# A change to a kernel

A Trainium2 kernel in raw Bass. Each change is traced through the code before it is run; then its result is given, and at the end why.

## The inputs

The reference program's inputs, by name, type and shape:

~~~text
x: float32 [2, 2048, 512]
ctx_1024: float32 [2, 154, 512]
mask_Bx1xSxS2_ik1: int32 [2, 1, 2048, 154]
L0_attn_w_qkv: float32 [1536, 512]
L0_attn_b_qkv: float32 [1536]
L0_attn_w_o: float32 [512, 512]
L0_attn_b_o: float32 [512]
L0_xattn_W_q: float32 [512, 512]
L0_xattn_b_q: float32 [512]
L0_xattn_W_k: float32 [512, 512]
L0_xattn_b_k: float32 [512]
L0_xattn_W_v: float32 [512, 512]
L0_xattn_b_v: float32 [512]
L0_xattn_W_o: float32 [512, 512]
L0_xattn_b_o: float32 [512]
L0_ffn_W_r: float32 [512, 512]
L0_ffn_W_k: float32 [512, 512]
L0_ffn_W_v: float32 [512, 512]
L0_ffn_mu_r: float32 [512]
L0_ffn_mu_k: float32 [512]
~~~

## The kernel

This version passes the check below. Parts that the changes do not touch are left out, as marked.

~~~python
import numpy as np
import concourse.bass as bass
from concourse import mybir
from concourse.alu_op_type import AluOpType as ALU
F32 = mybir.dt.float32
F32R = mybir.dt.float32r
I32 = mybir.dt.int32
ACT = mybir.ActivationFunctionType
P = 128
B, S, D = 2, 2048, 512
KT = D // P
CTX = 154
HEADS, DK = 16, D // 16
HPG = P // DK
HG = HEADS // HPG
GK = HPG * CTX
SELF_DH = 64
GT = 256
TPG = GT // P
NG = B * S // GT
GPB = NG // B
RING = 4
V_TILES = -(-B * CTX // P)
UNITS = HG * TPG
EPS = 1e-5
SCALE = float(DK) ** -0.5
NEG = -float(2.0 ** 100)
HUGE = 3.0e38
COLS = ("self_bq", "self_bv", "cross_bq", "cross_bk", "mu_r", "mu_k")
LATE_WEIGHTS = ("cross_wo", "ffn_wk", "ffn_wr", "ffn_wv")
ROWS = ("self_bk", "self_bv_row", "self_bo", "cross_bv", "cross_bo")
class Flag:
    def __init__(self, nc, ctx, name, per=1, step=1):
        self.sem, self.per, self.step = ctx.enter_context(nc.semaphore(name)), per, step
        self.up = (self.sem, step)
    def at(self, n, k=None):
        return self.sem, (n * self.per + (self.per if k is None else k)) * self.step
class Map:
    def __init__(self, nc):
        self.nc, self.at, self.end = nc, -(-nc.sbuf_base // 32) * 32, nc.sbuf_usable_end
        self.spots = {}
    def place(self, name, shape, dtype=F32):
        size = 4 * int(np.prod(shape[1:]))
        t = self.nc.alloc_sbuf_tensor_at(name, list(shape), dtype, offset=self.at)
        self.spots[name] = self.at
        self.at += -(-size // 32) * 32
        assert self.at <= self.end, (name, self.at, self.end)
        return t
    def pair(self, name, shape):
        return self.place(name + "_hi", shape, F32R), self.place(name + "_lo", shape, F32R)
    def shared(self, name, shape, dtype=F32):
        return self.nc.alloc_sbuf_tensor_at(name, list(shape), dtype, offset=self.at)
    def over(self, spot, name, shape, plus=0, dtype=F32):
        return self.nc.alloc_sbuf_tensor_at(name, list(shape), dtype, offset=self.spots[spot] + plus)
    def raw_pair(self, name, shape):
        hi = self.place(name + "_hi", shape, F32R)
        raw = self.shared(name + "_raw", shape)
        return raw, hi, self.place(name + "_lo", shape, F32R)
def f32(ap):
    return ap.bitcast(F32)
def three_pass(pe, out, sta, mov, first=True, last=True):
    pe.matmul(out, sta[0], mov[0], start=first, stop=False, skip_group_check=True)
    pe.matmul(out, sta[0], mov[1], start=False, stop=False, skip_group_check=True)
    return pe.matmul(out, sta[1], mov[0], start=False, stop=last, skip_group_check=True)
def lower_blocks():
    return [(i, j) for i in range(KT) for j in range(i) if j * P < min(i * P, D - 2 * P)]
def head_blocks():
    for q in range(KT):
        for h in range(2):
            yield q, slice(h * SELF_DH, (h + 1) * SELF_DH), slice(q * P + h * SELF_DH, q * P + (h + 1) * SELF_DH)
def prologue(nc, io, mem, banks, weights, kv, m_in, xt, x_ring, place, fold_in):
# ... lines 72 to 84 left out
    TILES = B * S // P
    HALF = TILES // B
# ... lines 87 to 93 left out
        row = b * CTX
# ... lines 95 to 108 left out
        flag = lambda name, per=1, step=1: Flag(nc, ctx, name, per, step)
# ... lines 110 to 126 left out
        def sp_program(sp):
            def load(j):
                if j >= RING:
                    sp.wait_ge(*split_lo.at(j - RING))
                    sp.wait_ge(*summed.at(j - RING))
                sp.dma_start(x_in[j % RING][:], io["x_rows"][j * P:(j + 1) * P, :]).then_inc(*x_here[j % RING].up)
            for j in range(RING):
                load(j)
            sp.dma_start(ctx_t[:], wide("ctx_cols")).then_inc(*ctx_in.up)
            sp.dma_start(w_v[:], wide("cross_wv")).then_inc(*wv_in.up)
            sp.dma_start(w_k[:], wide("cross_wk")).then_inc(*wk_in.up)
            sp.dma_start(bv_row[:], io["rows"][3:4, :].broadcast_to([P, D])).then_inc(*bv_in.up)
            sp.dma_start(col_sb[:], io["cols"]).then_inc(*cols_in.up)
            for j in range(RING, 3 * RING):
                load(j)
            sp.wait_ge(*v_sum.at(0))
            sp.wait_ge(*zeroed.at(0))
            for dst, src in placements:
                sp.dma_start(dst, src).then_inc(*placed.up)
            for j in range(3 * RING, TILES):
                load(j)
            sp.wait_ge(*gram_mm.at(TILES - 1))
            sp.wait_ge(*split_lo.at(TILES - 1))
            sp.wait_ge(*summed.at(TILES - 1))
            sp.dma_start(xt_in[:], wide("x_cols")[:, :, 0:GT]).then_inc(*xt_here.up)
            sp.wait_ge(*placed.at(0))
        def act_program(act):
            def high(*tiles):
                for j in tiles:
                    act.wait_ge(*x_here[j % RING].at(j // RING))
                    if j >= RING:
                        act.wait_ge(*gram_mm.at(j - RING))
                    act.activation(x_hi[j % RING][:], x_in[j % RING][:], ACT.Copy).then_inc(*split_hi.up)
            def weight_high(i):
                raw, hi, _ = weights[early[i]]
                act.wait_ge(*w_here[early[i]].at(0))
                act.activation(hi[:], raw[:], ACT.Copy).then_inc(*w_high.up)
            def take_sums(b):
                act.wait_ge(*gram_mm.at((b + 1) * HALF - 1))
                for i in range(1, KT, 2):
                    c0 = min(i * P, D - 2 * P)
                    act.activation(g[b][:, i, c0:D], gram[b][i][:, c0:D], ACT.Copy).then_inc(*g_act.up)
            high(0, 1, 2, 3, 4, 5, 6, 7)
            for name in early:
                act.dma_start(weights[name][0][:], wide(name)).then_inc(*w_here[name].up)
            for name in ("self_wv", "self_wk", "self_wo", "self_wq"):
                act.dma_start(f[name][:], wide(name)).then_inc(*fold_in.up)
            for r, name in enumerate(("self_bk", "self_bv", "self_bo")):
                act.dma_start(f[name][:], io["rows"][r:r + 1, :].broadcast_to([P, D])).then_inc(*fold_in.up)
            act.wait_ge(*cols_in.at(0))
            for m in range(KT):
                act.wait_ge(*k_mm.at(0, m + 1))
                act.activation(kt[:, m, :], gram[1][(m - 1) % KT][:, 0:B * CTX], ACT.Identity,
                               bias=bk[:, m:m + 1]).then_inc(*k_ok.up)
            high(*range(8, 19))
            take_sums(0)
            high(19, 20, 21, 22, 23)
            for i in range(len(early)):
                weight_high(i)
                high(2 * i + 24, 2 * i + 25)
            for q in range(KT):
                act.wait_ge(*u_mm.at(0, q + 1))
                act.activation(g[0][:, q, :], u_bank[q][:], ACT.Copy).then_inc(*u_ok.up)
            take_sums(1)
            act.wait_ge(*xt_here.at(0))
            act.activation(xt_hi[:], xt_in[:], ACT.Copy).then_inc(*xt_high.up)
            for i in range(KT):
                act.wait_ge(*m_mm.at(0, i + 1))
                act.activation(t[0][:, i, :], m_bank[i][:], ACT.Copy).then_inc(*m_out.up)
                act.wait_ge(*m_eye.at(0, i + 1))
                act.activation(m_hi[:, i, :], t[0][:, i, :], ACT.Copy).then_inc(*m_high.up)
        def dve_program(dve):
            def low(*tiles):
                for j in tiles:
                    dve.wait_ge(*split_hi.at(j))
                    if j >= RING:
                        dve.wait_ge(*gram_mm.at(j - RING))
                    i = j % RING
                    dve.tensor_tensor(x_lo[i][:], x_in[i][:], f32(x_hi[i][:]), ALU.subtract).then_inc(*split_lo.up)
            def weight_low(i):
                raw, hi, lo = weights[early[i]]
                dve.wait_ge(*w_high.at(i))
                dve.tensor_tensor(lo[:], raw[:], f32(hi[:]), ALU.subtract).then_inc(*w_low.up)
            def take_sums(b):
                dve.wait_ge(*gram_mm.at((b + 1) * HALF - 1))
                for i in range(0, KT, 2):
                    c0 = min(i * P, D - 2 * P)
                    dve.tensor_copy(g[b][:, i, c0:D], gram[b][i][:, c0:D]).then_inc(*g_dve.up)
            def take_mirror(b):
                dve.wait_ge(*s_mm.at(b))
                dve.tensor_copy(f["s_col"][:, b, :], s_bank[b][:, 0:KT]).then_inc(*s_ok.up)
                dve.wait_ge(*mirror_mm.at(b))
                for n, (i, j) in enumerate(lower):
                    dve.tensor_copy(g[b][:, i, j * P:(j + 1) * P],
                                    mirror_bank[b][n // KT][:, n % KT * P:(n % KT + 1) * P]).then_inc(*g_whole.up)
            def take_t(*parts):
                for i in parts:
                    dve.wait_ge(*t_mm.at(0, i + 1))
                    dve.scalar_tensor_tensor(t[0][:, i, :], f["self_bv"][:], f["s_col"][:, 0, i:i + 1], t_bank[i][:],
                                             ALU.mult, ALU.add).then_inc(*t_ok.up)
# ... lines 227 to 273 left out
        def pool_program(pool):
            pool.memset(ident[:], 0.0).then_inc(*made.up)
            pool.memset(x_sum[:], 0.0).then_inc(*made.up)
            pool.wait_ge(*made.at(1))
            pool.affine_select(out=ident[:], in_=ident[:], compare_op=ALU.not_equal, fill=1.0, base=0,
                               pattern=[[-1, P]], channel_multiplier=1)
            def add(j):
                b = j // HALF
                pool.wait_ge(*x_here[j % RING].at(j // RING))
                if j:
                    pool.wait_ge(*summed.at(j - 1))
                pool.tensor_tensor(x_sum[:, b, :], x_sum[:, b, :], x_in[j % RING][:], ALU.add).then_inc(*summed.up)
            for j in range(RING):
                add(j)
            pool.memset(ones[:], 1.0).then_inc(*zeroed.up)
            pool.memset(v_rest[:], 0.0).then_inc(*zeroed.up)
            for j in range(RING, 2 * RING):
                add(j)
            pool.wait_ge(*k_mm.at(0))
            pool.wait_ge(*v_sum.at(0))
            for b in range(B):
                m = pool.memset(kv_t[b][:], 0.0)
            m.then_inc(*zeroed.up)
            for j in range(2 * RING, TILES):
                add(j)
# ... lines 299 to 311 left out
            def mirror(b):
                pe.wait_ge(*g_dve.at(b))
                pe.wait_ge(*g_act.at(b))
                pe.wait_ge(*summed.at((b + 1) * HALF - 1))
                for k in range(KT):
                    m = pe.matmul(s_bank[b][:, k:k + 1], x_sum[:, b, k * P:(k + 1) * P], ones[:, 0:1], start=True, stop=True)
                m.then_inc(*s_mm.up)
                for n, (i, j) in enumerate(lower):
                    m = pe.transpose(mirror_bank[b][n // KT][:, n % KT * P:(n % KT + 1) * P],
                                     g[b][:, j, i * P:(i + 1) * P], ident[:])
                m.then_inc(*mirror_mm.up)
            def t_product(*parts):
                for i in parts:
                    for k in range(KT):
                        m = pe.matmul(t_bank[i][:], g[0][:, k, i * P:(i + 1) * P], f["self_wv"][:, k, :],
                                      start=(k == 0), stop=(k == KT - 1))
                    m.then_inc(*t_mm.up)
# ... lines 329 to 405 left out
    tile["gate"] = mem.place("gate_then_y", [P, TPG, D])
# ... lines 407 to 409 left out
    ka_hi = mem.place("k_act_hi", [P, KT, GT], F32R)
# ... lines 411 to 413 left out
def layers(nc, io, mem, tile, psum, weights, kv, m_in, xt, park, fold, out):
# ... lines 415 to 428 left out
    d0, d1 = (x[:] for x in psum[3:5])
    LAST = NG - 1
    rest_t, value = rv_bank[:, 0:GT], rv_bank[:, GT:2 * GT]
    live = lambda n: 0 <= n < NG
# ... lines 433 to 435 left out
    with ExitStack() as ctx:
        x1, prob, rest, x2 = ([tile[f"{x}{i}"] for i in range(2)] for x in ("x1_", "prob", "rest", "x2_"))
        q, pt, ot_hi, ot_lo, x2t, diff = (tile[x] for x in ("q", "prob_t", "ot_hi", "ot_lo", "x2t", "diff"))
        mixed, mix = ({g: tile["mix_" + g][part] for g in "kr"} for part in (0, slice(1, 3)))
        relu, square, ka_hi, ka_lo = tile["k_act"]
        gate = y3 = tile["gate"]
        mask_in = mem.place("mask_in", [P, TPG, CTX], I32)
        mask_add = [mem.place(f"mask_add{i}", [P, TPG, CTX]) for i in range(2)]
        norm = {k: (mem.place(f"stats_{k}", [P, TPG, 6]), mem.place(f"moments_{k}", [P, TPG, 2]),
                    mem.place(f"var_{k}", [P, TPG]), mem.place(f"rstd_{k}", [P, TPG])) for k in (1, 2, 3)}
        neg_half = mem.place("neg_half", [P, TPG])
        minus_one = mem.place("minus_one", [P, HPG])
        row_min, row_sum, row_inv = (mem.place(x, [P, 2, TPG, HPG]) for x in ("row_min", "row_sum", "row_inv"))
        two = {"y": (d1, d0), "x1": (d1, d0), "q": (d0, d1), "o": (d1, d0), "x2": (d0, d1), "k": (d0, d1), "r": (d1, d0),
               "v": (d0, d1)}
        free = [s_bank[:, i, :] for i in range(HPG)]
        last = {("o", LAST): (d0, d1), ("x2", LAST - 1): (d1, d0), ("r", LAST - 2): (d0, d1), ("r", LAST - 1): free[0:2],
                ("r", LAST): free[0:2], ("x2", LAST): free[2:4], ("v", LAST): free[2:4]}
        bank = lambda kind, n, i: last.get((kind, n), two[kind])[i]
        flag = lambda name, per=1, step=1: Flag(nc, ctx, name, per, step)
        setup = flag("constants", 4)
        w_here, w_hi_ok, w_lo_ok, bo_here = flag("wv_here", 1, 16), flag("wv_hi"), flag("wv_lo"), flag("bo_here", 1, 16)
        ft_mm, ft_ok, ft0_mm, ft0_ok = flag("fold_t_mm", KT), flag("fold_t_ok", KT), flag("fold_t0_mm"), flag("fold_t0_ok")
        fkv_mm, fkv_ok = flag("fold_kv_mm"), flag("fold_kv_ok", 2 * KT)
        fu_mm, fu_ok, fc_mm, fc_ok = flag("fold_u_mm", KT), flag("fold_u_ok", KT), flag("fold_c_mm"), flag("fold_c_ok")
        fm_mm, fm_out, fm_eye = (flag(x, KT) for x in ("fold_m_mm", "fold_m_out", "fold_m_eye"))
        m_here, c_here = flag("m_here", 1, 16), flag("c_here", 1, 16)
        m_hi_ok, m_lo_ok = flag("m_hi"), flag("m_lo")
        x_here, x_hi_ok, x_lo_ok = flag("x_here", 1, 16), flag("x_hi_ok"), flag("x_lo_ok")
        y_mm, y_sum = flag("y_mm", TPG), flag("y_sum", TPG)
        ln_stat, ln_mom, ln_ok = ({k: flag(f"{x}{k}", TPG) for k in (1, 2, 3)} for x in ("stat", "mom", "ln"))
        ln_var, ln_rstd = ({k: flag(f"{x}{k}") for k in (1, 2, 3)} for x in ("var", "rstd"))
        tr1_mm, x1t_hi_ok, x1t_lo_ok, x1_bo = flag("tr1_mm", TPG), flag("x1t_hi", TPG), flag("x1t_lo", TPG), flag("x1_bo")
        q_mm, q_out = flag("q_mm", 2), flag("q_out", 2)
        mask_here, mask_ok = flag("mask_here", 1, 16), flag("mask_ok")
        s_mm = flag("s_mm", HG)
        s_min, p_exp, p_inv, p_norm, t_mm, t_out = (
            flag(x, UNITS) for x in ("s_min", "p_exp", "p_inv", "p_norm", "t_mm", "t_out"))
        rest_mm, rest_out, pv_mm, ot_hi_ok, ot_lo_ok = (
            flag(x, HG) for x in ("rest_mm", "rest_out", "pv_mm", "ot_hi", "ot_lo"))
        o_mm, o_sum = flag("o_mm", TPG), flag("o_sum", TPG)
        tr2_mm, x2t_out, carried, diff_ok = flag("tr2_mm", TPG), flag("x2t_out", TPG), flag("carried"), flag("diff_ok")
        mix_ok, mix_hi, mix_lo = ({g: flag(x + g) for g in "kr"} for x in ("mixed_ok_", "mix_hi_", "mix_lo_"))
        k_mm, k_relu, k_sq, ka_hi_ok, ka_lo_ok = (flag(x, 2) for x in ("k_mm", "k_relu", "k_sq", "ka_hi", "ka_lo"))
        r_mm, r_out, v_mm, v_out, v_sum = (flag(x, TPG) for x in ("r_mm", "r_out", "v_mm", "v_out", "v_sum"))
        out_kept = flag("out_kept", 1, 16)
        def sp_program(sp):
            def load_mask(n):
                if n:
                    sp.wait_ge(*mask_ok.at(n - 1))
                sp.dma_start(mask_in[:], io["mask"][n * GT:(n + 1) * GT, :]
                             .rearrange("(t p) c -> p t c", p=P)).then_inc(*mask_here.up)
            def load_x(n):
                sp.wait_ge(*q_mm.at(n - 1))
                sp.dma_start(x_in[:], x_cols[:, :, n * GT:(n + 1) * GT]).then_inc(*x_here.up)
            def load_batch(b):
                sp.wait_ge(*y_mm.at(b * GPB - 1))
                sp.dma_start(m_raw[:], m_park.rearrange("p (k n) -> p k n", k=KT)).then_inc(*m_here.up)
                sp.wait_ge(*y_sum.at(b * GPB - 1))
                sp.dma_start(c_row[:], c_park).then_inc(*c_here.up)
            def store(n):
                sp.wait_ge(*ln_ok[3].at(n))
                sp.dma_start(out[n * GT:(n + 1) * GT, :].rearrange("(t p) d -> p t d", p=P),
                             y3[:]).then_inc(*out_kept.up)
            load_mask(0)
            sp.dma_start(bo_row[:], io["rows"][4:5, :].broadcast_to([P, D])).then_inc(*bo_here.up)
            for n in range(-1, NG + 3):
                a, e = n + 1, n - 2
                if n == 1:
                    sp.wait_ge(*fc_ok.at(0))
                    sp.dma_start(c_park, fold["c_row"][:]).then_inc(*parked.up)
                    sp.wait_ge(*fm_mm.at(0))
                    sp.dma_start(raw["ffn_wv"][:], io["ffn_wv"].rearrange("(k p) n -> p k n", p=P)).then_inc(*w_here.up)
                    sp.wait_ge(*fm_eye.at(0))
                    sp.dma_start(m_park.rearrange("p (k n) -> p k n", k=KT), t1[:]).then_inc(*parked.up)
                if live(e - 1):
                    store(e - 1)
                if live(a) and a % GPB == GPB - 1 and a + 1 < NG:
                    load_batch(batch(a) + 1)
                if live(a + 1):
                    load_mask(a + 1)
                    load_x(a + 1)
            sp.wait_ge(*bo_here.at(0))
            sp.wait_ge(*out_kept.at(NG - 1))
        def act_program(act):
            def weight_high():
                act.wait_ge(*w_here.at(0))
                act.activation(w["ffn_wv"][0][:], raw["ffn_wv"][:], ACT.Copy).then_inc(*w_hi_ok.up)
            def take_u():
                for k in range(KT):
                    act.wait_ge(*fu_mm.at(0, k + 1))
                    act.activation(g1[:, k, :], (d1, d0)[k % 2][:], ACT.Copy).then_inc(*fu_ok.up)
            def take_m(i):
                act.wait_ge(*fm_mm.at(0, i + 1))
                act.activation(t1[:, i, :], (d1, d0)[i % 2][:], ACT.Copy).then_inc(*fm_out.up)
            def x_high(n):
                act.wait_ge(*x_here.at(n - 1))
                act.activation(xt_hi[:], x_in[:], ACT.Copy).then_inc(*x_hi_ok.up)
            def x1t_high(n, t):
                act.wait_ge(*tr1_mm.at(n, t + 1))
                act.activation(xt_hi[:, :, t * P:(t + 1) * P], by_k(bank("x1", n, t)), ACT.Copy).then_inc(*x1t_hi_ok.up)
            def take_q(n, h):
                act.wait_ge(*q_mm.at(n, h + 1))
                if n:
                    act.wait_ge(*s_mm.at(n - 1, 2 * h + 2))
                for i in range(2):
                    g = 2 * h + i
                    m = act.activation(q[:, g, :], bank("q", n, h)[:, i * GT:(i + 1) * GT], ACT.Identity, bias=bq[:, g:g + 1])
                m.then_inc(*q_out.up)
            def exponentials(n, g, t):
                buf = g % 2
                act.wait_ge(*s_min.at(n, g * TPG + t + 1))
                for h in range(HPG):
                    keys = prob[buf][:, t, h * CTX:(h + 1) * CTX]
                    m = act.activation(keys, keys, ACT.Exp, bias=row_min[:, buf, t, h:h + 1], scale=-1.0,
                                       accum_out=row_sum[:, buf, t, h:h + 1])
                m.then_inc(*p_exp.up)
            def take_turned(n, g, t):
                act.wait_ge(*t_mm.at(n, g * TPG + t + 1))
                if n + g:
                    act.wait_ge(*pv_mm.at(n, g))
                act.activation(pt[:, 0:HPG, t * P:(t + 1) * P], t_bank[:].rearrange("p (c n) -> p c n", c=HPG),
                               ACT.Copy).then_inc(*t_out.up)
            def take_rest(n, g):
                act.wait_ge(*rest_mm.at(n, g + 1))
                act.activation(pt[:, HPG, :], rest_t, ACT.Copy).then_inc(*rest_out.up)
            def o_high(n, g):
                act.wait_ge(*pv_mm.at(n, g + 1))
                if n:
                    act.wait_ge(*o_mm.at(n - 1))
                act.activation(ot_hi[:, g, :], value, ACT.Copy).then_inc(*ot_hi_ok.up)
            def k_relu_half(n, h):
                kt2 = slice(2 * h, 2 * h + 2)
                act.wait_ge(*k_mm.at(n, h + 1))
                if n:
                    act.wait_ge(*v_mm.at(n - 1))
                act.activation(relu[:, kt2, :], halves(bank("k", n, h)), ACT.Relu).then_inc(*k_relu.up)
            def k_high(n, h):
                kt2 = slice(2 * h, 2 * h + 2)
                act.wait_ge(*k_sq.at(n, h + 1))
                act.activation(ka_hi[:, kt2, :], square[:, kt2, :], ACT.Copy).then_inc(*ka_hi_ok.up)
            def r_gate(n, t):
                act.wait_ge(*r_mm.at(n, t + 1))
                if n:
                    act.wait_ge(*out_kept.at(n - 1))
                act.activation(gate[:, t, :], bank("r", n, t)[:], ACT.Tanh, scale=0.5).then_inc(*r_out.up)
            def turned_x2(n, t):
                act.wait_ge(*tr2_mm.at(n, t + 1))
                act.wait_ge(*carried.at(n))
                act.activation(x2t[:, :, 1 + t * P:1 + (t + 1) * P], by_k(bank("x2", n, t)),
                               ACT.Copy).then_inc(*x2t_out.up)
            def mix_high(n, g):
                act.wait_ge(*mix_ok[g].at(n))
                act.activation(mix[g][0][:], mixed[g][:], ACT.Copy).then_inc(*mix_hi[g].up)
# ... lines 590 to 690 left out
            exponentials(LAST, 3, 1)
            o_high(LAST, 2)
            take_turned(LAST, 3, 0)
            mix_high(LAST - 1, "k")
            take_turned(LAST, 3, 1)
            take_rest(LAST, 3)
            k_relu_half(LAST - 1, 0)
            o_high(LAST, 3)
            k_high(LAST - 1, 0)
            k_relu_half(LAST - 1, 1)
            k_high(LAST - 1, 1)
            mix_high(LAST - 1, "r")
            for t in range(TPG):
                r_gate(LAST - 1, t)
            for t in range(TPG):
                turned_x2(LAST, t)
            for g in "kr":
                mix_high(LAST, g)
            for h in range(2):
                k_relu_half(LAST, h)
                k_high(LAST, h)
            for t in range(TPG):
                r_gate(LAST, t)
        def dve_program(dve):
            def weight_low():
                dve.wait_ge(*w_hi_ok.at(0))
                dve.tensor_tensor(w["ffn_wv"][1][:], raw["ffn_wv"][:], f32(w["ffn_wv"][0][:]),
                                  ALU.subtract).then_inc(*w_lo_ok.up)
            def take_t():
                for i in range(KT):
                    dve.wait_ge(*ft_mm.at(0, i + 1))
                    dve.scalar_tensor_tensor(t1[:, i, :], fold["self_bv"][:], s_col[:, 1, i:i + 1], s_bank[:, i, :],
                                             ALU.mult, ALU.add).then_inc(*ft_ok.up)
                dve.wait_ge(*ft0_mm.at(0))
                dve.scalar_tensor_tensor(t0_col[:, 1, :], col_sb[:, KT:2 * KT], float(S), t_bank[:, 0:KT],
                                         ALU.mult, ALU.add).then_inc(*ft0_ok.up)
            def take_kv():
                dve.wait_ge(*fkv_mm.at(0))
                dve.wait_ge(*ft0_ok.at(0))
                for k, r, c in head_blocks():
                    dve.scalar_tensor_tensor(kv_t1[r, k, r], fold["self_bk"][r, c], t0_col[r, 1, k:k + 1], d0[r, c],
                                             ALU.mult, ALU.add).then_inc(*fkv_ok.up)
            def take_c():
                dve.wait_ge(*fc_mm.at(0))
                dve.tensor_tensor(fold["c_row"][:], d0[:], fold["self_bo"][:], ALU.add).then_inc(*fc_ok.up)
            def add_one():
                for i in range(KT):
                    cols = slice(i * P, (i + 1) * P)
                    dve.wait_ge(*fm_out.at(0, i + 1))
                    dve.tensor_tensor(t1[:, i, cols], t1[:, i, cols], ident[:], ALU.add).then_inc(*fm_eye.up)
            def make_mask(n):
                dve.wait_ge(*mask_here.at(n))
                dve.tensor_scalar(mask_add[n % 2][:], mask_in[:], 0.0, NEG, ALU.is_equal, ALU.mult).then_inc(*mask_ok.up)
            def moments(key, n, t, rows):
                st, mo, var, _ = norm[key]
                dve.bn_stats(st[:, t, :], rows[:, t, :]).then_inc(*ln_stat[key].up)
                dve.wait_ge(*ln_stat[key].at(n, t + 1))
                dve.bn_aggr(mo[:, t, :], st[:, t, :]).then_inc(*ln_mom[key].up)
                if t == TPG - 1:
                    dve.wait_ge(*ln_mom[key].at(n))
                    if n:
                        dve.wait_ge(*ln_rstd[key].at(n - 1))
                    dve.tensor_scalar(var[:], mo[:, :, 1], EPS, None, ALU.add).then_inc(*ln_var[key].up)
            def normalise(key, n, rows):
                _, mo, _, rs = norm[key]
                dve.wait_ge(*ln_rstd[key].at(n))
                for t in range(TPG):
                    dve.tensor_scalar(rows[:, t, :], rows[:, t, :], mo[:, t, 0:1], rs[:, t:t + 1],
                                      ALU.subtract, ALU.mult).then_inc(*ln_ok[key].up)
            def y_finish(n, t):
                rows = x1[n % 2]
                dve.wait_ge(*y_mm.at(n, t + 1))
                if n == GPB and t == 0:
                    dve.wait_ge(*c_here.at(0))
                dve.tensor_tensor(rows[:, t, :], bank("y", n, t)[:], c_row[:], ALU.add).then_inc(*y_sum.up)
                dve.wait_ge(*y_sum.at(n, t + 1))
                moments(1, n, t, rows)
            def x1t_low(n, t):
                cols = slice(t * P, (t + 1) * P)
                dve.wait_ge(*x1t_hi_ok.at(n, t + 1))
                dve.tensor_tensor(xt_lo[:, :, cols], by_k(bank("x1", n, t)), f32(xt_hi[:, :, cols]),
                                  ALU.subtract).then_inc(*x1t_lo_ok.up)
            def masked_min(n, g, t):
                buf = g % 2
                if g + t == 0:
                    dve.wait_ge(*mask_ok.at(n))
                dve.wait_ge(*s_mm.at(n, g + 1))
                for h in range(HPG):
                    m = dve.tensor_tensor_reduce(prob[buf][:, t, h * CTX:(h + 1) * CTX],
                                                 s_bank[:, h, t * CTX:(t + 1) * CTX], mask_add[n % 2][:, t, :],
                                                 -SCALE, HUGE, ALU.add, ALU.min, row_min[:, buf, t, h:h + 1])
                m.then_inc(*s_min.up)
            def o_low(n, g):
                dve.wait_ge(*ot_hi_ok.at(n, g + 1))
                dve.tensor_tensor(ot_lo[:, g, :], value, f32(ot_hi[:, g, :]), ALU.subtract).then_inc(*ot_lo_ok.up)
            def o_finish(n, t):
                rows = x2[n % 2]
                dve.wait_ge(*o_mm.at(n, t + 1))
                dve.wait_ge(*x1_bo.at(n))
                dve.tensor_tensor(rows[:, t, :], bank("o", n, t)[:], x1[n % 2][:, t, :], ALU.add).then_inc(*o_sum.up)
                dve.wait_ge(*o_sum.at(n, t + 1))
                moments(2, n, t, rows)
            def carry(n):
                first, last = x2t[:, :, 0:1], x2t[:, :, GT:GT + 1]
                if n:
                    for g in "rk":
                        dve.wait_ge(*mix_ok[g].at(n - 1))
                if n % GPB == 0:
                    dve.memset(first, 0.0).then_inc(*carried.up)
                else:
                    dve.tensor_copy(first, last).then_inc(*carried.up)
            def difference(n):
                dve.wait_ge(*x2t_out.at(n))
                dve.wait_ge(*carried.at(n))
                dve.tensor_tensor(diff[:], x2t[:, :, 1:1 + GT], x2t[:, :, 0:GT], ALU.subtract).then_inc(*diff_ok.up)
            def blend(n, g):
                c0 = {"k": 5 * KT, "r": 4 * KT}[g]
                dve.wait_ge(*diff_ok.at(n))
                if n == 0:
                    dve.wait_ge(*parked.at(0))
                else:
                    dve.wait_ge(*{"k": k_mm, "r": r_mm}[g].at(n - 1))
                for k in range(KT):
                    m = dve.scalar_tensor_tensor(mixed[g][:, k, :], diff[:, k, :], col_sb[:, c0 + k:c0 + k + 1],
                                                 x2t[:, k, 0:GT], ALU.mult, ALU.add)
                m.then_inc(*mix_ok[g].up)
            def k_mix_low(n):
                dve.wait_ge(*mix_hi["k"].at(n))
                dve.tensor_tensor(mix["k"][1][:], mixed["k"][:], f32(mix["k"][0][:]),
                                  ALU.subtract).then_inc(*mix_lo["k"].up)
            def k_square(n, h):
                kt2 = slice(2 * h, 2 * h + 2)
                dve.wait_ge(*k_relu.at(n, h + 1))
                dve.scalar_tensor_tensor(square[:, kt2, :], halves(bank("k", n, h)), 0.0, relu[:, kt2, :],
                                         ALU.max, ALU.mult).then_inc(*k_sq.up)
            def k_low(n, h):
                kt2 = slice(2 * h, 2 * h + 2)
                dve.wait_ge(*ka_hi_ok.at(n, h + 1))
                dve.tensor_tensor(ka_lo[:, kt2, :], square[:, kt2, :], f32(ka_hi[:, kt2, :]),
                                  ALU.subtract).then_inc(*ka_lo_ok.up)
            def v_finish(n, t):
                dve.wait_ge(*r_out.at(n, t + 1))
                dve.wait_ge(*v_mm.at(n, t + 1))
                dve.scalar_tensor_tensor(y3[:, t, :], gate[:, t, :], 1.0, bank("v", n, t)[:], ALU.add,
                                         ALU.mult).then_inc(*v_out.up)
                dve.wait_ge(*v_out.at(n, t + 1))
                dve.scalar_tensor_tensor(y3[:, t, :], y3[:, t, :], 0.5, x2[n % 2][:, t, :], ALU.mult,
                                         ALU.add).then_inc(*v_sum.up)
                dve.wait_ge(*v_sum.at(n, t + 1))
                moments(3, n, t, y3)
            dve.wait_ge(*setup.at(0))
            make_mask(0)
            for n in range(-1, LAST):
                a, f, e = n + 1, n - 1, n - 2
                if live(e - 1):
                    v_finish(e - 1, 1)
                if live(f):
                    o_low(f, 3)
                if live(e):
                    k_square(e, 0)
                if live(n):
                    masked_min(n, 1, 0)
                if live(e):
# ... lines 854 to 908 left out
                if a == GPB - 1:
                    dve.wait_ge(*m_hi_ok.at(0))
                    dve.tensor_tensor(m_lo[:], m_raw[:], f32(m_hi[:]), ALU.subtract).then_inc(*m_lo_ok.up)
                masked_min(a, 0, 0)
                masked_min(a, 0, 1)
# ... lines 914 to 940 left out
            v_finish(LAST - 2, 1)
            k_square(LAST - 1, 0)
            o_low(LAST, 3)
            k_low(LAST - 1, 0)
            normalise(3, LAST - 2, y3)
            k_square(LAST - 1, 1)
            k_low(LAST - 1, 1)
            for t in range(TPG):
                o_finish(LAST, t)
            normalise(2, LAST, x2[LAST % 2])
            difference(LAST)
            blend(LAST, "k")
            v_finish(LAST - 1, 0)
            k_mix_low(LAST)
            v_finish(LAST - 1, 1)
            blend(LAST, "r")
            k_square(LAST, 0)
            k_low(LAST, 0)
            normalise(3, LAST - 1, y3)
            k_square(LAST, 1)
            k_low(LAST, 1)
            for t in range(TPG):
                v_finish(LAST, t)
            normalise(3, LAST, y3)
        def pool_program(pool):
            def x_low(n):
                pool.wait_ge(*x_hi_ok.at(n - 1))
                pool.tensor_tensor(xt_lo[:], x_in[:], f32(xt_hi[:]), ALU.subtract).then_inc(*x_lo_ok.up)
            def scale(key, n):
                _, _, var, rs = norm[key]
                pool.wait_ge(*ln_var[key].at(n))
                if n:
                    pool.wait_ge(*ln_ok[key].at(n - 1))
                pool.tensor_tensor(rs[:], var[:], neg_half[:], ALU.pow).then_inc(*ln_rstd[key].up)
            def weigh(n, g, t):
                buf, u = g % 2, g * TPG + t
# ... lines 977 to 980 left out
                pool.tensor_tensor(row_inv[:, buf, t, :], row_sum[:, buf, t, :], minus_one[:],
                                   ALU.pow).then_inc(*p_inv.up)
                pool.wait_ge(*p_inv.at(n, u + 1))
                if n * HG + g >= 2:
                    pool.wait_ge(*rest_mm.at(n, g - 1))
                pool.tensor_tensor(after, keys[:, :, P:CTX], inv.broadcast_to([P, HPG, CTX - P]), ALU.mult)
                pool.tensor_tensor(keys[:, :, 0:P], keys[:, :, 0:P], inv.broadcast_to([P, HPG, P]),
                                   ALU.mult).then_inc(*p_norm.up)
            def r_mix_low(n):
                pool.wait_ge(*mix_hi["r"].at(n))
                pool.tensor_tensor(mix["r"][1][:], mixed["r"][:], f32(mix["r"][0][:]),
                                   ALU.subtract).then_inc(*mix_lo["r"].up)
            def add_bias(n):
                rows = x1[n % 2]
                pool.wait_ge(*tr1_mm.at(n))
                pool.tensor_tensor(rows[:], rows[:], bo_row[:].unsqueeze(1).broadcast_to([P, TPG, D]),
                                   ALU.add).then_inc(*x1_bo.up)
            for t in rest:
                pool.memset(t[:], 0.0).then_inc(*setup.up)
            pool.memset(minus_one[:], -1.0).then_inc(*setup.up)
            pool.memset(neg_half[:], -0.5).then_inc(*setup.up)
            pool.wait_ge(*setup.at(0))
            pool.wait_ge(*bo_here.at(0))
            for n in range(-1, LAST):
                a, f, e = n + 1, n - 1, n - 2
                if live(e - 1):
                    scale(3, e - 1)
                if a:
                    x_low(a)
                if live(n):
# ... lines 1011 to 1025 left out
                weigh(a, 0, 0)
                weigh(a, 0, 1)
            scale(3, LAST - 3)
            for t in range(TPG):
                weigh(LAST, 1, t)
            scale(2, LAST - 1)
            for g in (2, 3):
                for t in range(TPG):
                    weigh(LAST, g, t)
            scale(3, LAST - 2)
            r_mix_low(LAST - 1)
            scale(2, LAST)
            scale(3, LAST - 1)
            r_mix_low(LAST)
            scale(3, LAST)
        def pe_program(pe):
            def row_product(to, sta, mov, t):
                cols = slice(t * P, (t + 1) * P)
                for k in range(KT):
                    m = three_pass(pe, to[:], (sta[0][:, k, cols], sta[1][:, k, cols]),
                                   (mov[0][:, k, :], mov[1][:, k, :]), first=(k == 0), last=(k == KT - 1))
                return m
            def column_product(to, weight, mov, h):
                for i in range(2):
                    cols = slice((2 * h + i) * P, (2 * h + i + 1) * P)
                    for k in range(KT):
                        m = three_pass(pe, to[:, i * GT:(i + 1) * GT], (weight[0][:, k, cols], weight[1][:, k, cols]),
                                       (mov[0][:, k, :], mov[1][:, k, :]), first=(k == 0), last=(k == KT - 1))
                return m
            def turn(to, rows, t):
                for k in range(KT):
                    m = pe.transpose(to[:, k * P:(k + 1) * P], rows[:, t, k * P:(k + 1) * P], ident[:])
                return m
            def fold_t(*parts):
                for i in parts:
                    for k in range(KT):
                        m = pe.matmul(s_bank[:, i, :], g1[:, k, i * P:(i + 1) * P], fold["self_wv"][:, k, :],
                                      start=(k == 0), stop=(k == KT - 1))
                    m.then_inc(*ft_mm.up)
            def fold_t0():
                for c in range(KT):
                    for k in range(KT):
                        m = pe.matmul(t_bank[:, c:c + 1], fold["self_wv"][:, k, c * P:(c + 1) * P], s_col[:, 1, k:k + 1],
                                      start=(k == 0), stop=(k == KT - 1))
                m.then_inc(*ft0_mm.up)
            def fold_kv():
                pe.wait_ge(*ft_ok.at(0))
                pe.wait_ge(*q_out.at(0, 1))
                for c in range(KT):
                    for k in range(KT):
                        m = pe.matmul(d0[:, c * P:(c + 1) * P], t1[:, k, c * P:(c + 1) * P],
                                      fold["self_wk"][:, k, c * P:(c + 1) * P], start=(k == 0), stop=(k == KT - 1))
                m.then_inc(*fkv_mm.up)
            def fold_u():
                pe.wait_ge(*fkv_ok.at(0))
                for c in range(KT):
                    if c < 2:
                        pe.wait_ge(*y_sum.at(1, c + 1))
                    else:
                        pe.wait_ge(*fu_ok.at(0, c - 1))
                    pe.matmul((d1, d0)[c % 2][:], kv_t1[:, c, :], fold["self_wo"][:, c, :],
                              start=True, stop=True).then_inc(*fu_mm.up)
            def fold_c():
                pe.wait_ge(*fu_ok.at(0))
                for c in range(KT):
                    m = pe.matmul(d0[:], fold["bq_wide"][:, c, :], g1[:, c, :], start=(c == 0), stop=(c == KT - 1))
                m.then_inc(*fc_mm.up)
# ... lines 1093 to 1128 left out
            def q_product(n, h):
                pe.wait_ge(*x1t_lo_ok.at(n))
                if h == 1 and n >= 3:
                    pe.wait_ge(*k_sq.at(n - 3, 2))
                elif h == 1 and n == 1:
                    pe.wait_ge(*fm_out.at(0, 1))
                column_product(bank("q", n, h), w["cross_wq"], (xt_hi, xt_lo), h).then_inc(*q_mm.up)
# ... lines 1136 to 1175 left out
            def o_product(n, t):
                if t == 0:
                    pe.wait_ge(*ot_lo_ok.at(n))
                if n == LAST:
                    pe.wait_ge(*k_sq.at(n - 1, t + 1))
                elif t == 0 and n >= 2:
                    pe.wait_ge(*v_out.at(n - 2, 2))
                elif t == 0 and n:
                    pe.wait_ge(*q_out.at(n + 1, 2))
                elif n:
                    pe.wait_ge(*k_sq.at(n - 1, 1))
                else:
                    pe.wait_ge(*fm_out.at(0, 3 + t))
                row_product(bank("o", n, t), (ot_hi, ot_lo), w["cross_wo"], t).then_inc(*o_mm.up)
            def x2_turn(n, t):
                pe.wait_ge(*ln_ok[2].at(n, t + 1))
                if n == LAST:
                    pe.wait_ge(*s_min.at(n))
                elif t == 0 and n == LAST - 1:
                    pe.wait_ge(*k_sq.at(n - 1, 2))
                elif t == 0:
                    pe.wait_ge(*y_sum.at(n + 2, 2))
                elif n:
                    pe.wait_ge(*r_out.at(n - 1, 1))
                else:
                    pe.wait_ge(*y_sum.at(2, 1))
                turn(bank("x2", n, t), x2[n % 2], t).then_inc(*tr2_mm.up)
            def k_product(n, h):
                pe.wait_ge(*mix_lo["k"].at(n))
                if h == 0 and n:
                    pe.wait_ge(*v_out.at(n - 1, 1))
                elif h == 1 and n >= LAST - 1:
                    pe.wait_ge(*v_out.at(n - 1, 2))
                elif h == 1 and n == LAST - 2:
                    pe.wait_ge(*o_sum.at(n + 1, 1))
                elif h == 1:
                    pe.wait_ge(*x1t_lo_ok.at(n + 3, 1))
                column_product(bank("k", n, h), w["ffn_wk"], mix["k"], h).then_inc(*k_mm.up)
            def r_product(n, t):
                if t == 0:
                    pe.wait_ge(*mix_lo["r"].at(n))
                if n == LAST:
                    pe.wait_ge(*r_out.at(n - 1, t + 1))
                elif n == LAST - 1:
                    pe.wait_ge(*s_min.at(LAST))
                elif t == 0 and n == LAST - 2:
                    pe.wait_ge(*o_sum.at(n + 1, 2))
                elif t == 0:
                    pe.wait_ge(*y_sum.at(n + 3, 1))
                else:
                    pe.wait_ge(*x2t_out.at(n + 1, 1))
                row_product(bank("r", n, t), mix["r"], w["ffn_wr"], t).then_inc(*r_mm.up)
            def v_product(n, t):
                if n + t == 0:
                    pe.wait_ge(*w_lo_ok.at(0))
                pe.wait_ge(*ka_lo_ok.at(n))
                if n == LAST:
                    pe.wait_ge(*x2t_out.at(n, t + 1))
                elif n == LAST - 1:
                    pe.wait_ge(*o_sum.at(LAST, t + 1))
                elif n < LAST - 2:
                    pe.wait_ge(*q_out.at(n + 3, t + 1))
                elif t == 0:
                    pe.wait_ge(*x2t_out.at(n + 1, 2))
                else:
                    pe.wait_ge(*r_out.at(n, 2))
                row_product(bank("v", n, t), (ka_hi, ka_lo), w["ffn_wv"], t).then_inc(*v_mm.up)
            for n in range(-1, LAST):
                a, f, e = n + 1, n - 1, n - 2
                if live(e):
                    k_product(e, 0)
                if n == 0:
                    fold_kv()
                if n == 1:
                    fold_m(3)
                if live(n):
                    scores(n, 1)
                    transposes(n, 0, 0)
                if live(f):
                    o_product(f, 0)
# ... lines 1256 to 1337 left out
            transposes(LAST, 2, 1)
            v_product(LAST - 2, 0)
            values(LAST, 2)
            transposes(LAST, 3, 0)
            v_product(LAST - 2, 1)
            transposes(LAST, 3, 1)
            k_product(LAST - 1, 0)
            values(LAST, 3)
            k_product(LAST - 1, 1)
            o_product(LAST, 0)
            o_product(LAST, 1)
            r_product(LAST - 1, 0)
            r_product(LAST - 1, 1)
            x2_turn(LAST, 0)
            x2_turn(LAST, 1)
            v_product(LAST - 1, 0)
            v_product(LAST - 1, 1)
            for h in range(2):
                k_product(LAST, h)
            for product in (r_product, v_product):
                for t in range(TPG):
                    product(LAST, t)
        with nc.Block():
            sp_program(nc.sync)
            act_program(nc.scalar)
            dve_program(nc.vector)
            pool_program(nc.gpsimd)
            pe_program(nc.tensor)
def decoder_layer(nc, whole, io, out):
    from contextlib import ExitStack
    m_park = nc.dram_tensor("m_scratch", (P, KT * D), F32, kind="Internal").ap()
    c_park = nc.dram_tensor("c_scratch", (P, D), F32, kind="Internal").ap()
    mem = Map(nc)
    ident = mem.place("ident", [P, P])
# ... lines 1372 to 1383 left out
    main_at, mem.at = mem.at, ring_at
    x_ring = [(mem.place(f"x_rows{i}", [P, D]), *mem.pair(f"x_rows{i}", [P, D])) for i in range(RING)]
    assert mem.at <= main_at
    mem.at = main_at
# ... lines 1388 to 1390 left out
    KB = 1024
    square, row, narrow = [P, KT, D], [P, D], [P, KT, P]
# ... lines 1393 to 1409 left out
    with ExitStack() as ctx:
        banks = [ctx.enter_context(nc.psum_tensor(f"bank{i}", [P, D], F32)) for i in range(8)]
        prologue(nc, io, mem, banks, weights, kv, m, xt, x_ring, place, fold_in)
    with ExitStack() as ctx:
        psum = [ctx.enter_context(nc.psum_tensor(name, shape, F32)) for name, shape in
# ... lines 1415 to 1417 left out
def kernel(**inputs):
# ... lines 1419 to 1427 left out
    cols = {"self_bq": b_q, "self_bv": b_v, "cross_bq": a["L0_xattn_b_q"], "cross_bk": a["L0_xattn_b_k"],
            "mu_r": a["L0_ffn_mu_r"], "mu_k": a["L0_ffn_mu_k"]}
    rows = {"self_bk": b_k, "self_bv_row": b_v, "self_bo": a["L0_attn_b_o"], "cross_bv": a["L0_xattn_b_v"],
            "cross_bo": a["L0_xattn_b_o"]}
# ... lines 1432 to 1444 left out
    io = {n: nc.dram_tensor(n, v.shape, mybir.dt.from_np(v.dtype), kind="ExternalInput").ap() for n, v in arrays.items()}
    out = nc.dram_tensor("out", (B * S, D), F32, kind="ExternalOutput").ap()
# ... lines 1447 to 1451 left out
~~~

## The check

Each version is built for the chip and then run in the instruction-level simulator with its race detector on. The run must end, and the outputs must be finite and agree with the reference within bounds. A version can fail by a data race, a semaphore race, a deadlock, NaN or inf, wrong values, a read of memory that it has not written, or a refusal by the build. The simulator fills memory that was never written with NaN and refuses most reads of bytes that still belong to an earlier tile.

## Change 1, to the kernel above

~~~diff
--- before.py
+++ after.py
@@ -450,7 +450,7 @@
                "v": (d0, d1)}
         free = [s_bank[:, i, :] for i in range(HPG)]
         last = {("o", LAST): (d0, d1), ("x2", LAST - 1): (d1, d0), ("r", LAST - 2): (d0, d1), ("r", LAST - 1): free[0:2],
-                ("r", LAST): free[0:2], ("x2", LAST): free[2:4], ("v", LAST): free[2:4]}
+                ("r", LAST): free[0:2], ("x2", LAST): free[2:4]}
         bank = lambda kind, n, i: last.get((kind, n), two[kind])[i]
         flag = lambda name, per=1, step=1: Flag(nc, ctx, name, per, step)
         setup = flag("constants", 4)
@@ -479,6 +479,10 @@
         k_mm, k_relu, k_sq, ka_hi_ok, ka_lo_ok = (flag(x, 2) for x in ("k_mm", "k_relu", "k_sq", "ka_hi", "ka_lo"))
         r_mm, r_out, v_mm, v_out, v_sum = (flag(x, TPG) for x in ("r_mm", "r_out", "v_mm", "v_out", "v_sum"))
         out_kept = flag("out_kept", 1, 16)
+        parts = ((0, slice(0, D), free[2]), (1, slice(0, D // 2), free[3]), (1, slice(D // 2, D), d0))
+        end_mm, end_gated, end_sum, end_stat = (flag(x, len(parts)) for x in ("end_mm", "end_gated", "end_sum", "end_stat"))
+        end_mom, end_var, end_rstd, end_ok = (flag(x, TPG) for x in ("end_mom", "end_var", "end_rstd", "end_ok"))
+        end_kept = flag("end_kept", TPG, 16)
         def sp_program(sp):
             def load_mask(n):
                 if n:
@@ -508,7 +512,7 @@
                     sp.dma_start(raw["ffn_wv"][:], io["ffn_wv"].rearrange("(k p) n -> p k n", p=P)).then_inc(*w_here.up)
                     sp.wait_ge(*fm_eye.at(0))
                     sp.dma_start(m_park.rearrange("p (k n) -> p k n", k=KT), t1[:]).then_inc(*parked.up)
-                if live(e - 1):
+                if live(e - 1) and e - 1 < LAST:
                     store(e - 1)
                 if live(a) and a % GPB == GPB - 1 and a + 1 < NG:
                     load_batch(batch(a) + 1)
@@ -516,7 +520,12 @@
                     load_mask(a + 1)
                     load_x(a + 1)
             sp.wait_ge(*bo_here.at(0))
-            sp.wait_ge(*out_kept.at(NG - 1))
+            for t in range(TPG):
+                row = LAST * GT + t * P
+                sp.wait_ge(*end_ok.at(0, t + 1))
+                sp.dma_start(out[row:row + P, :], y3[:, t, :]).then_inc(*end_kept.up)
+            sp.wait_ge(*out_kept.at(LAST - 1))
+            sp.wait_ge(*end_kept.at(0))
         def act_program(act):
             def weight_high():
                 act.wait_ge(*w_here.at(0))
@@ -700,10 +709,10 @@
             k_relu_half(LAST - 1, 1)
             k_high(LAST - 1, 1)
             mix_high(LAST - 1, "r")
-            for t in range(TPG):
-                r_gate(LAST - 1, t)
+            r_gate(LAST - 1, 0)
             for t in range(TPG):
                 turned_x2(LAST, t)
+            r_gate(LAST - 1, 1)
             for g in "kr":
                 mix_high(LAST, g)
             for h in range(2):
@@ -838,6 +847,32 @@
                                          ALU.add).then_inc(*v_sum.up)
                 dve.wait_ge(*v_sum.at(n, t + 1))
                 moments(3, n, t, y3)
+            def end_finish(i):
+                t, cols, to = parts[i]
+                st, mo, var, _ = norm[3]
+                dve.wait_ge(*r_out.at(LAST, t + 1))
+                dve.wait_ge(*end_mm.at(0, i + 1))
+                dve.scalar_tensor_tensor(y3[:, t, cols], gate[:, t, cols], 1.0, to[:, cols], ALU.add,
+                                         ALU.mult).then_inc(*end_gated.up)
+                dve.wait_ge(*end_gated.at(0, i + 1))
+                dve.scalar_tensor_tensor(y3[:, t, cols], y3[:, t, cols], 0.5, x2[LAST % 2][:, t, cols], ALU.mult,
+                                         ALU.add).then_inc(*end_sum.up)
+                dve.wait_ge(*end_sum.at(0, i + 1))
+                if i == 1:
+                    dve.wait_ge(*end_mom.at(0, 1))
+                dve.bn_stats(st[:, i // 2, :], y3[:, t, cols]).then_inc(*end_stat.up)
+                if i != 1:
+                    dve.wait_ge(*end_stat.at(0, i + 1))
+                    dve.bn_aggr(mo[:, t, :], st[:, 0, :] if t == 0 else st[:].rearrange("p t s -> p (t s)")).then_inc(
+                        *end_mom.up)
+                    dve.wait_ge(*end_mom.at(0, t + 1))
+                    dve.wait_ge(*ln_rstd[3].at(LAST - 1))
+                    dve.tensor_scalar(var[:, t:t + 1], mo[:, t, 1:2], EPS, None, ALU.add).then_inc(*end_var.up)
+            def end_normalise(t):
+                _, mo, _, rs = norm[3]
+                dve.wait_ge(*end_rstd.at(0, t + 1))
+                dve.tensor_scalar(y3[:, t, :], y3[:, t, :], mo[:, t, 0:1], rs[:, t:t + 1],
+                                  ALU.subtract, ALU.mult).then_inc(*end_ok.up)
             dve.wait_ge(*setup.at(0))
             make_mask(0)
             for n in range(-1, LAST):
@@ -950,18 +985,18 @@
             normalise(2, LAST, x2[LAST % 2])
             difference(LAST)
             blend(LAST, "k")
-            v_finish(LAST - 1, 0)
+            blend(LAST, "r")
             k_mix_low(LAST)
-            v_finish(LAST - 1, 1)
-            blend(LAST, "r")
-            k_square(LAST, 0)
-            k_low(LAST, 0)
+            for t in range(TPG):
+                v_finish(LAST - 1, t)
             normalise(3, LAST - 1, y3)
-            k_square(LAST, 1)
-            k_low(LAST, 1)
+            for h in range(2):
+                k_square(LAST, h)
+                k_low(LAST, h)
+            for i in range(len(parts)):
+                end_finish(i)
             for t in range(TPG):
-                v_finish(LAST, t)
-            normalise(3, LAST, y3)
+                end_normalise(t)
         def pool_program(pool):
             def x_low(n):
                 pool.wait_ge(*x_hi_ok.at(n - 1))
@@ -995,6 +1030,11 @@
                 pool.wait_ge(*tr1_mm.at(n))
                 pool.tensor_tensor(rows[:], rows[:], bo_row[:].unsqueeze(1).broadcast_to([P, TPG, D]),
                                    ALU.add).then_inc(*x1_bo.up)
+            def end_scale(t):
+                _, _, var, rs = norm[3]
+                pool.wait_ge(*end_var.at(0, t + 1))
+                pool.wait_ge(*ln_ok[3].at(LAST - 1))
+                pool.tensor_tensor(rs[:, t:t + 1], var[:, t:t + 1], neg_half[:, t:t + 1], ALU.pow).then_inc(*end_rstd.up)
             for t in rest:
                 pool.memset(t[:], 0.0).then_inc(*setup.up)
             pool.memset(minus_one[:], -1.0).then_inc(*setup.up)
@@ -1035,9 +1075,10 @@
             scale(3, LAST - 2)
             r_mix_low(LAST - 1)
             scale(2, LAST)
+            r_mix_low(LAST)
             scale(3, LAST - 1)
-            r_mix_low(LAST)
-            scale(3, LAST)
+            for t in range(TPG):
+                end_scale(t)
         def pe_program(pe):
             def row_product(to, sta, mov, t):
                 cols = slice(t * P, (t + 1) * P)
@@ -1229,9 +1270,7 @@
                 if n + t == 0:
                     pe.wait_ge(*w_lo_ok.at(0))
                 pe.wait_ge(*ka_lo_ok.at(n))
-                if n == LAST:
-                    pe.wait_ge(*x2t_out.at(n, t + 1))
-                elif n == LAST - 1:
+                if n == LAST - 1:
                     pe.wait_ge(*o_sum.at(LAST, t + 1))
                 elif n < LAST - 2:
                     pe.wait_ge(*q_out.at(n + 3, t + 1))
@@ -1240,6 +1279,16 @@
                 else:
                     pe.wait_ge(*r_out.at(n, 2))
                 row_product(bank("v", n, t), (ka_hi, ka_lo), w["ffn_wv"], t).then_inc(*v_mm.up)
+            def end_product():
+                pe.wait_ge(*ka_lo_ok.at(LAST))
+                pe.wait_ge(*x2t_out.at(LAST))
+                for t, cols, to in parts:
+                    rows = slice(t * P, (t + 1) * P)
+                    for k in range(KT):
+                        m = three_pass(pe, to[:, cols], (ka_hi[:, k, rows], ka_lo[:, k, rows]),
+                                       (w["ffn_wv"][0][:, k, cols], w["ffn_wv"][1][:, k, cols]),
+                                       first=(k == 0), last=(k == KT - 1))
+                    m.then_inc(*end_mm.up)
             for n in range(-1, LAST):
                 a, f, e = n + 1, n - 1, n - 2
                 if live(e):
@@ -1347,16 +1396,16 @@
             o_product(LAST, 0)
             o_product(LAST, 1)
             r_product(LAST - 1, 0)
-            r_product(LAST - 1, 1)
             x2_turn(LAST, 0)
             x2_turn(LAST, 1)
+            r_product(LAST - 1, 1)
             v_product(LAST - 1, 0)
             v_product(LAST - 1, 1)
             for h in range(2):
                 k_product(LAST, h)
-            for product in (r_product, v_product):
-                for t in range(TPG):
-                    product(LAST, t)
+            for t in range(TPG):
+                r_product(LAST, t)
+            end_product()
         with nc.Block():
             sp_program(nc.sync)
             act_program(nc.scalar)
~~~

### Trace

1. Hunks in order.
 - `last` loses `("v", LAST)`.
 - New: `parts` = (t0, cols 0:512, `free[2]`), (t1, 0:256, `free[3]`), (t1, 256:512, `d0`), plus nine `end_*` semaphores.
 - SP: `store` only for tiles below LAST; two row stores of `y3` on `end_kept`; final waits changed.
 - ACT: `r_gate(LAST - 1, 1)` moves behind `turned_x2(LAST, *)`.
 - DVE: `end_finish` and `end_normalise` added; `blend(LAST, "r")` now precedes `k_mix_low` and `v_finish(LAST - 1, *)`; `normalise(3, LAST - 1)` now precedes `k_square(LAST, 0)`; `v_finish(LAST)` and `normalise(3, LAST)` removed.
 - Pool: `end_scale` added; `r_mix_low(LAST)` before `scale(3, LAST - 1)`; `scale(3, LAST)` removed.
 - PE: `v_product` loses its LAST branch; `end_product` added; `r_product(LAST - 1, 1)` moves behind both `x2_turn(LAST, *)`.

2. Names and semaphore supply. `parts` is also the star argument of `fold_t`, where it is local and shadows nothing needed. `row` is local to `sp_program`. The printed flags of `layers` come to 85; nine more make 94, of the 256 on the core, of which some are reserved.

3. Removed signals. `v_mm.at(LAST)`, `v_out.at(LAST)`, `ln_ok[3].at(LAST)` and `ln_rstd[3].at(LAST)` never arrive. Among the printed waiters, `k_relu_half` uses `v_mm.at(n - 1)`, at most LAST-1; `k_product` uses `v_out.at(n - 1, ..)`; `store` is cut by `e - 1 < LAST`; `scale` waits on `ln_ok[3].at(n - 1)`. Nothing printed waits for the missing values.

4. Does SP count right? Stores 0..LAST-1 give LAST*16, and `out_kept.at(LAST - 1)` is (LAST-1+1)*16, equal. `end_kept.at(0)` is 2*16 = 32, the full total of two DMAs. The Trainium skill's DMA page warns that an intermediate value on a shared semaphore proves little; only the full 32 is awaited here.

5. PE tail and banks.
 - k(LAST-1): `d0`, `d1`. o(LAST): `d0`, `d1` behind `k_sq.at(LAST - 1, t + 1)`.
 - r(LAST-1, 0) in `free[0]` behind `s_min.at(LAST)`; x2(LAST) in `free[2]`, `free[3]` behind the same; r(LAST-1, 1) in `free[1]` behind the same.
 - v(LAST-1) in `d0`, `d1` behind `o_sum.at(LAST, t + 1)`.
 - k(LAST, 0) in `d0` behind `v_out.at(LAST - 1, 1)`; k(LAST, 1) in `d1` behind `v_out.at(LAST - 1, 2)`.
 - r(LAST, t) in `free[t]` behind `r_out.at(LAST - 1, t + 1)`.
 The moved r product shares no bank with the x2 turns that ACT is reading, so bank collision by reordering is excluded.

6. Is each bank of `end_product` free? `free[2]` and `free[3]` last held x2(LAST), read only by `turned_x2`, and `pe.wait_ge(*x2t_out.at(LAST))` needs both. `d0` last held k(LAST, 0), read by `k_relu_half` (ACT) and `k_square` (DVE). `ka_lo_ok.at(LAST)` counts both `k_low`; each waits for `ka_hi_ok`, whose producer waits for `k_sq`, whose producer waits for `k_relu`. Both readers are therefore finished.

7. Accumulation of the three parts. Each starts with `first=(k == 0)` in its own bank. The skill's PSUM page says `first_mm` clears bits over a whole bank; since the parts lie in three banks, the two halves of tile 1 cannot clear each other. PE writes part i+1 while DVE reads part i: again different banks. Shapes: stationary 128x128, moving 128x512 or 128x256, output `to[:, cols]` of the same width, 2048 bytes at most.

8. Could the new order deadlock? Followed by engine:
 - ACT `r_gate(LAST - 1, 0)` needs `r_mm` 1 of LAST-1, which PE issues before the turns, and `out_kept.at(LAST - 2)`, fed by DVE's earlier `normalise(3, LAST - 2)`.
 - `turned_x2` needs the turns, which need `normalise(2, LAST)`, which needs pool `scale(2, LAST)`, queued after `r_mix_low(LAST - 1)`; ACT's `mix_high(LAST - 1, "r")` is ahead. `carry(LAST)` is not in the printed lines; nothing is concluded on it.
 - DVE `blend(LAST, "r")` needs the full `r_mm.at(LAST - 1)`; `r_product(LAST - 1, 1)` waits only for `s_min`, after the turns. It comes.
 - `k_mix_low(LAST)` needs `mix_high(LAST, "k")`, behind `r_gate(LAST - 1, 1)`, which needs the same r product. It comes.

9. Second half of that chain. `v_finish(LAST - 1, t)` needs `v_product(LAST - 1, t)`, which needs `o_sum(LAST)` and `ka_lo_ok(LAST-1)`, both done. `normalise(3, LAST - 1)` needs pool `scale(3, LAST - 1)`, now behind `r_mix_low(LAST)`; that waits for `mix_high(LAST, "r")`, fed by `blend(LAST, "r")`, already ahead on DVE. With the old DVE order the pool move would still resolve; with the new one it resolves earlier. `k_square(LAST, 0)` behind `normalise` blocks ACT only temporarily, since `normalise` needs nothing of k(LAST). `r_gate(LAST)` needs `store(LAST - 1)`, fed by that `normalise`. No cycle found.

10. Does the earlier `blend(LAST, "r")` overwrite a live `mixed["r"]`? Readers for LAST-1 are ACT `mix_high` and pool `r_mix_low`. Its wait on `r_mm.at(LAST - 1)` follows `mix_lo["r"].at(n)` in `r_product`, which follows both. The tile overlays of the mix buffers are partly unprinted.

11. `end_finish` by hand, `i // 2` = 0, 0, 1.
 - i=0: `st[:, 0]` from 512 columns, `end_stat` 1, aggregate to `mo[:, 0]`, `end_mom` 1.
 - i=1: `st[:, 0]` is overwritten after `end_mom.at(0, 1)`, so the read is over; `end_stat` 2.
 - i=2: `st[:, 1]`, wait for `end_stat` 3, aggregate 12 values into `mo[:, 1]`.
 Both halves have 256 elements, and the base already aggregates a six-value record; two concatenated records are contiguous in `st`. The skill does not state the 12-value form's rules. Each statistic covers the right row tile, no record is missing.

12. Same-engine reads after writes. The skill's VectorE page says DRAIN does not make these safe. `end_gated`, `end_sum`, `end_stat` and `end_mom` are each awaited before the dependent read. `var[:, t:t+1]` is written after `ln_rstd[3].at(LAST - 1)`, so pool has read the old value. `end_scale` writes `rs` after `ln_ok[3].at(LAST - 1)`, so DVE has read it; `end_normalise` waits for `end_rstd`.

13. Is `gate` (the same bytes as `y3`) ready and unread? ACT writes tile t after `out_kept.at(LAST - 1)`; `end_finish` waits `r_out.at(LAST, t + 1)` and one PSUM input only is used. Part 1 touches columns 0:256, part 2 columns 256:512, so no half is gated twice. The SP store of row tile 0 overlaps DVE writes of tile 1, disjoint bytes; each store waits its own `end_ok`.

14. Weighing. Banks, counters and the statistics all close on printed lines. The riskiest new access is the write of part 2 into `d0`, closed by `pe.wait_ge(*ka_lo_ok.at(LAST))` through the k chain; next is the 12-value `bn_aggr` form. The forecast is that the version passes, with the remaining doubt on that operand form and on unprinted overlays.

Verdict before the run: it passes the check (chance of passing: 88 in 100).

### Result

The version passed the check. It also gave the right result on a Trainium2 chip.

## Why change 1 passed

A near version failed with a data race:

~~~text
PsumBankConflict: PSUM bank conflict (core 0): DVE READ(scores) and the earlier PE WRITE(scores) both use PSUM bank 3, partitions 0-31, and nothing orders them: the earlier instruction is PE instruction #5578 and engine DVE is only synchronized with PE instructions through #5566.
Prior Instruction I-12865 :  PE Matmult out=[dt.float32@scores_set+1792:[[2048, 128], [1, 256]]] in=[dt.float32r@ffn_wv_hi_71_set+1792:[[2048, 128], [1, 256]], dt.float32r@k_act_lo_116_set+896:[[1024, 128], [1, 128]]] start_tensor_calc=False stop_tensor_calc=True tile_size=(128, 128) tile_position=(0, 0)  update:S[end_mm]++1
[cut]
~~~

From that version to this one:

~~~diff
--- before.py
+++ after.py
@@ -451,5 +451,5 @@
         free = [s_bank[:, i, :] for i in range(HPG)]
         last = {("o", LAST): (d0, d1), ("x2", LAST - 1): (d1, d0), ("r", LAST - 2): (d0, d1), ("r", LAST - 1): free[0:2],
-                ("r", LAST): free[0:2], ("x2", LAST): free[2:4], ("v", LAST): free[2:4]}
+                ("r", LAST): free[0:2], ("x2", LAST): free[2:4]}
         bank = lambda kind, n, i: last.get((kind, n), two[kind])[i]
         flag = lambda name, per=1, step=1: Flag(nc, ctx, name, per, step)
@@ -480,5 +480,5 @@
         r_mm, r_out, v_mm, v_out, v_sum = (flag(x, TPG) for x in ("r_mm", "r_out", "v_mm", "v_out", "v_sum"))
         out_kept = flag("out_kept", 1, 16)
-        parts = ((0, slice(0, D)), (1, slice(0, D // 2)), (1, slice(D // 2, D)))
+        parts = ((0, slice(0, D), free[2]), (1, slice(0, D // 2), free[3]), (1, slice(D // 2, D), d0))
         end_mm, end_gated, end_sum, end_stat = (flag(x, len(parts)) for x in ("end_mm", "end_gated", "end_sum", "end_stat"))
         end_mom, end_var, end_rstd, end_ok = (flag(x, TPG) for x in ("end_mom", "end_var", "end_rstd", "end_ok"))
@@ -849,9 +849,9 @@
                 moments(3, n, t, y3)
             def end_finish(i):
-                t, cols = parts[i]
+                t, cols, to = parts[i]
                 st, mo, var, _ = norm[3]
                 dve.wait_ge(*r_out.at(LAST, t + 1))
                 dve.wait_ge(*end_mm.at(0, i + 1))
-                dve.scalar_tensor_tensor(y3[:, t, cols], gate[:, t, cols], 1.0, bank("v", LAST, t)[:, cols], ALU.add,
+                dve.scalar_tensor_tensor(y3[:, t, cols], gate[:, t, cols], 1.0, to[:, cols], ALU.add,
                                          ALU.mult).then_inc(*end_gated.up)
                 dve.wait_ge(*end_gated.at(0, i + 1))
@@ -1283,8 +1283,8 @@
                 pe.wait_ge(*ka_lo_ok.at(LAST))
                 pe.wait_ge(*x2t_out.at(LAST))
-                for t, cols in parts:
+                for t, cols, to in parts:
                     rows = slice(t * P, (t + 1) * P)
                     for k in range(KT):
-                        m = three_pass(pe, bank("v", LAST, t)[:, cols], (ka_hi[:, k, rows], ka_lo[:, k, rows]),
+                        m = three_pass(pe, to[:, cols], (ka_hi[:, k, rows], ka_lo[:, k, rows]),
                                        (w["ffn_wv"][0][:, k, cols], w["ffn_wv"][1][:, k, cols]),
                                        first=(k == 0), last=(k == KT - 1))
~~~

The weakest place is row tile 1 of the last group, which is now computed in two halves. DVE reads columns 0:256 as soon as `end_mm` allows, while PE goes straight on to columns 256:512 with no wait in between. What keeps this right is `(1, slice(D // 2, D), d0)`: the second half goes to `d0`, the first stays in `free[3]`.

In the near version both halves used `bank("v", LAST, t)`, with `("v", LAST): free[2:4]`, so both were in `free[3]`. The message fits: the PE write is at `scores_set+1792`, and 1792 = 3 × 512 + 256, 256 columns wide. DVE is synchronized only through #5566, and #5578 is 12 instructions later. That equals KT × 3 = 12 matmuls, one part. The reading instruction is not printed, but it is likely the first `scalar_tensor_tensor` of `end_finish(1)`. Disjoint columns do not help. The PSUM page's rule is that two engines must be kept apart by bank × quadrant, and the message applies the same rule.

`d0` is itself free. It last held k(LAST, 0), and `pe.wait_ge(*ka_lo_ok.at(LAST))` follows `k_low`, `k_high`, `k_square` and `k_relu_half`, so both readers of that bank are done.

The trace in hindsight. The forecast was right. Step 7 decided it, with "PE part i+1 while DVE reads part i: again different banks" in substance, and step 6 closed the reuse of `d0`. The recount gives 85 printed flags plus 9, so 94; `out_kept` reaches LAST × 16 and `end_kept` 32; the three parts use three banks.

Step 14 ranks the reuse of `d0` first. The near version failed instead on the separation of the two halves, which step 7 had closed. Steps 8 and 10 left the unprinted `carry(LAST)` call and tile overlays open, and step 11 left the 12-value `bn_aggr` operand open. The passing simulator and chip runs settle these for this kernel.

To carry over. When a PSUM result is split so that one engine drains the first part while PE computes the next, check that the parts lie in different banks (or that a wait orders them), since disjoint columns of one bank still conflict. Then trace the wait that proves every reader of the borrowed bank has finished.
